# A change to a kernel

A Trainium2 kernel in raw Bass. Each change is traced through the code before it is run; then its result is given, and at the end why.

## The inputs

From the reference program:

~~~python
kernel_name = 'mk_sandwich_d2_jaxref_r8_4eff46'
~~~

The reference program's inputs, by name, type and shape:

~~~text
L0_attn_x: float32 [2, 512, 512]
L0_attn_codes_attn: int32 [4, 512, 512]
L0_attn_scales_attn: float32 [4, 512, 8]
L0_attn_codes_gu: int32 [2, 1792, 512]
L0_attn_scales_gu: float32 [2, 1792, 8]
L0_attn_codes_down: int32 [512, 1792]
L0_attn_scales_down: float32 [512, 28]
L0_attn_lora_A_h: float32 [6, 16, 512]
L0_attn_lora_A_down: float32 [16, 1792]
L0_attn_lora_B_attn: float32 [4, 512, 16]
L0_attn_lora_B_gu: float32 [2, 1792, 16]
L0_attn_lora_B_down: float32 [512, 16]
L0_ffn_W_base: float32 [512, 512]
L0_ffn_b_base: float32 [512]
L0_ffn_W_router: float32 [8, 512]
L0_ffn_b_router: float32 [8]
L0_ffn_lora_A: float32 [8, 512, 16]
L0_ffn_lora_B: float32 [8, 16, 512]
L1_attn_Wqkv: float32 [512, 544]
L1_attn_Wo: float32 [512, 512]
L1_ffn_W_gate: float32 [512, 8]
L1_ffn_b_gate: float32 [8]
L1_ffn_W_e: float32 [8, 512, 512]
L1_ffn_b_e: float32 [8, 512]
~~~

## The kernel

This version passes the check below. Parts that the changes do not touch are left out, as marked.

~~~python
from contextlib import ExitStack
import concourse.bass as bass
from concourse import mybir
F32 = mybir.dt.float32
F16 = mybir.dt.float16
BF16 = mybir.dt.bfloat16
I32 = mybir.dt.int32
U32 = mybir.dt.uint32
ALU = mybir.AluOpType
ACT = mybir.ActivationFunctionType
AX_X = mybir.AxisListType.X
P = 128
T = 1024
TT = T // P
D = 512
KC = D // P
HF = T // 512
INTER = 1792
OC = INTER // P
HEADS, HD = 32, 16
NE = 8
R = 16
WSCALE = 256.0
EPS = 1e-5
# ... lines 25 to 33 left out
N_ATTN, N_GU, N_DOWN = 8, 14, 7
N_HU = N_ATTN + N_GU + N_DOWN
# ... lines 36 to 40 left out
class Ring:
    def __init__(self, sem, name, slots, keys):
        self.slots = slots
        self.n = len(slots)
        self.index = {k: i for i, k in enumerate(keys)}
        assert len(self.index) == len(keys)
        self.full_sems = [sem(f"{name}_full{s}") for s in range(self.n)]
        self.free_sems = [sem(f"{name}_free{s}") for s in range(self.n)]
    def at(self, key):
        return self.slots[self.index[key] % self.n]
    def full(self, key):
        return self.full_sems[self.index[key] % self.n]
    def free(self, key):
        return self.free_sems[self.index[key] % self.n]
    def wait_free(self, eng, key):
        use = self.index[key] // self.n
        if use:
            eng.wait_ge(self.free(key), use)
    def wait_full(self, eng, key):
        eng.wait_ge(self.full(key), self.index[key] // self.n + 1)
    def wait_read(self, eng, key):
        eng.wait_ge(self.free(key), self.index[key] // self.n + 1)
    def wait_all_free(self, eng):
        total = len(self.index)
        for s in range(self.n):
            uses = (total - s + self.n - 1) // self.n
            if uses:
                eng.wait_ge(self.free_sems[s], uses)
def sandwich(nc, I, out):
    ctx = ExitStack()
    with ctx:
        sems = {}
        def S(name):
            if name not in sems:
                sems[name] = ctx.enter_context(nc.semaphore(name))
            return sems[name]
        ARENA = 207 * 1024
        arena = ctx.enter_context(nc.sbuf_tensor("arena", [P, ARENA // 4], F32))
        K = 1024
        def at(offset, cols, dt=F32):
            size = cols * {F32: 4, I32: 4, U32: 4, F16: 2, BF16: 2}[dt]
            assert offset % 4 == 0 and size % 4 == 0 and offset + size <= ARENA, (offset, size)
            v = arena[:, offset // 4:(offset + size) // 4]
            return v if dt == F32 else v.bitcast(dt)
        def grid(offset, a, b, dt=F32):
            return at(offset, a * b, dt).rearrange("p (a b) -> p a b", a=a)
# ... lines 87 to 90 left out
        XT = [grid(16 * K, KC, T, F16), grid(24 * K, KC, T, F16)]
# ... lines 92 to 99 left out
        MSUM = grid(104 * K, KC, D)
        PB = grid(132 * K, 4, 1024)
        NB = grid(148 * K, 2, 1024)
        LN_ = grid(156 * K, 3, 1024)
# ... lines 104 to 116 stand in the diff
        QW = [grid(o, KC, D, F16), grid(o + 4 * K, KC, D, F16)]
        o += 8 * K
        WOW = [grid(o, KC, D, F16), grid(o + 4 * K, KC, D, F16)]
        o += 8 * K
        BE = at(o, NE * D, F16)
# ... lines 122 to 129 left out
        KW = [grid(o, KC, P, F16), grid(o + K, KC, P, F16)]
        o += 2 * K
        VW = [grid(o, KC, HD, F16), grid(o + KC * HD * 2, KC, HD, F16)]
# ... lines 133 to 147 left out
        ONES = at(o, P, F16)
# ... lines 149 to 162 left out
        MV = {(s, w): small(2, 2) for s in "ABCD" for w in "xy"}
        SD = {(s, w): small(2, 1) for s in "ABCD" for w in "xy"}
        RS = {(s, w): small(2, 1) for s in "ABCD" for w in "xy"}
        NM = {(s, w): small(2, 1) for s in "ABCD" for w in "xy"}
# ... lines 167 to 173 left out
        GS = small(TT, NE)
        LT = small(NE, NE)
        CMP = small(2, NE * NE)
        QX = [grid(32 * K + 32 * K * b, HEADS, 512, F16) for b in range(HF)]
        ATTN = grid(96 * K, TT, D)
        Q16 = [grid(112 * K, KC, T, F16), grid(120 * K, KC, T, F16)]
        K16 = [at(128 * K, T, F16), at(130 * K, T, F16)]
        KX = at(201 * K, T, F16)
        V1 = grid(152 * K, TT, 32)
# ... lines 183 to 191 stand in the diff
        j_hf = [(j, hf) for j in range(KC) for hf in range(HF)]
        main = [("T", tt) for tt in range(TT)] + [("m", *t) for t in j_hf] + [("o", *t) for t in j_hf]
        for oc in range(OC):
            for hf in range(HF):
# ... lines 196 to 198 left out
        ring_d = Ring(S, "down", banks(0, 2), range(TT))
# ... lines 200 to 202 left out
        for s in range(STEPS_B):
            small_tiles += [("TC", s - 6)] if 0 <= s - 6 < TT else []
# ... lines 205 to 212 stand in the diff
        ring_max = Ring(S, "max", banks(0, 2), max_tiles)
        score_tiles = [(b, hg, j, hp) for b in range(HF) for hg in range(8) for j in range(4) for hp in range(2)]
# ... lines 215 to 228 stand in the diff
                  ("be0", I["b_e"][:, 0:2048], 2048, BE[:, 0:2048]), ("be1", I["b_e"][:, 2048:4096], 2048, BE[:, 2048:4096])]
# ... lines 230 to 235 stand in the diff
                                  ("a_down", 0, LA["down"], INTER), ("b_q", 0, LA_N + LB["qk"], D),
                                  ("b_k", R, LA_N + LB["qk"], D), ("b_v", 0, LA_N + LB["v"], D),
                                  ("b_o", 0, LA_N + LB["o"], D), ("b_down", 0, LA_N + LB["down"], D)):
            lora_loads.append((name, row, lambda p, col=col, n=n: L32[p:p + R, col:col + n]))
# ... lines 240 to 251 left out
        def flat(v):
            return v.rearrange("p a b -> p (a b)") if len(v.shape) == 3 else v
# ... lines 254 to 266 left out
        q_dram = [nc.dram_tensor(f"q_half{i}", (D, T), F16, kind="Internal").ap() for i in range(2)]
        k_dram = [nc.dram_tensor(f"k_half{i}", (HD, T), F16, kind="Internal").ap() for i in range(2)]
# ... lines 269 to 271 left out
        def _(sp):
# ... lines 273 to 308 left out
            for g in range(4):
                for name, row, dst in lora_loads:
                    sp.dma_start(dst(32 * g + row), I[name]).then_inc(S("lora_in"), 16)
            for n in range(2, N_HU - 1):
                load_half_unit(n)
            sp.wait_ge(S("h_low"), OC * HF)
            for h in range(2):
                sp.dma_start(X[:, 4 * h:4 * h + 4, :], I["x"][:, 4 * h:4 * h + 4, :]).then_inc(S(f"x_again{h}"), 16)
# ... lines 317 to 354 stand in the diff
                    sp.dma_start(m_dram[:, P * tt:P * tt + P], MROW[0:HEADS, P * tt:P * tt + P]).then_inc(S("m_out"), 16)
# ... lines 356 to 368 stand in the diff
            sp.wait_ge(S("out"), 16 * TT)
        @block.gpsimd
        def _(pool):
            nc.gpsimd.memset(L32[:, 0:LA_N], 0.0).then_inc(S("lora_zero_a"), 1)
            def scaled(n):
# ... lines 374 to 376 left out
                dst = MSUM[:, 2 * n:2 * n + 2, :] if n < 2 else v
# ... lines 378 to 381 left out
            def low(n):
                pool.wait_ge(S("w_high"), n - 3)
                nc.gpsimd.tensor_tensor(hu_weight(n, 1), PB[:, n % 4, :].rearrange("p (k o) -> p k o", k=2),
                                        hu_weight(n, 0), ALU.subtract).then_inc(S("w_low"), 1)
# ... lines 386 to 399 left out
                    nc.gpsimd.affine_select(out=MASKK, in_=MASKK, compare_op=ALU.is_ge, fill=NEG, base=0,
                                            pattern=[[1, P]], channel_multiplier=-1).then_inc(S("masks"), 1)
# ... lines 402 to 408 stand in the diff
                act.wait_ge(S(s + "y_stat"), 4 * tt + 2)
                nc.scalar.activation(SD[s, "y"][:, tt % 2, :], MV[s, "y"][:, tt % 2, 1:2], ACT.Sqrt, bias=eps).then_inc(S(s + "y_sd"), 1)
                act.wait_ge(S(s + "y_stat"), 4 * tt + 4)
                if tt >= 2:
                    act.wait_ge(S(s + "x_new"), tt - 1)
                nc.scalar.activation(out_tile, src, ACT.Identity, bias=NM[s, "y"][:, tt % 2, :],
                                     scale=RS[s, "y"][:, tt % 2, :]).then_inc(sig, 1)
            def ln_in_sd(s, tt):
                act.wait_ge(S(s + "x_stat"), 4 * tt + 2)
                nc.scalar.activation(SD[s, "x"][:, tt % 2, :], MV[s, "x"][:, tt % 2, 1:2], ACT.Sqrt, bias=EPS).then_inc(S(s + "x_sd"), 1)
            def ln_in(s, tt, xn, ring, key):
                act.wait_ge(S(s + "x_stat"), 4 * tt + 4)
                if tt >= 2:
                    ring.wait_full(act, key(tt - 2))
                nc.scalar.activation(xn[:, tt % 2, :], X[:, tt, :], ACT.Identity, bias=NM[s, "x"][:, tt % 2, :],
                                     scale=RS[s, "x"][:, tt % 2, :]).then_inc(S(s + "xn"), 1)
            def high(dst, src, scale, sig):
                nc.scalar.activation(dst, src, ACT.Copy, scale=scale).then_inc(sig, 1)
            def t_high(s, tt, ring, key):
                ring.wait_full(act, key)
                high(XT[0][:, :, P * tt:P * tt + P], ring.at(key).rearrange("p (k t) -> p k t", k=KC), 1.0, S(s + "t_high"))
# ... lines 430 to 466 left out
            for n in range(STEPS_A):
# ... lines 468 to 474 left out
                for kind, j, hf in taken_at.get(n, []):
                    key = (kind, j, hf)
                    tokens = slice(512 * hf, 512 * hf + 512)
# ... lines 478 to 482 left out
                    else:
                        i = j * HF + hf
                        if i >= 2:
                            ring_main.wait_read(act, ("u", (i - 2) // HF, (i - 2) % HF))
                        nc.scalar.activation(SG[:, i % 2, :], ring_main.at(key), ACT.Silu,
                                             scale=1 / WSCALE).then_inc(ring_main.free(key), 1)
                        ring_main.wait_read(act, ("u", j, hf))
# ... lines 490 to 500 stand in the diff
                    ring_s.wait_full(act, ("H", t))
                    high(HWT[:, t % 2, 0:P], ring_s.at(("H", t))[:, 0:P], 1.0, S("hw_high"))
                if 0 <= s - 6 < TT:
                    t_high("C", s - 6, ring_s, ("TC", s - 6))
# ... lines 505 to 518 left out
                if 0 <= s - 2 < TT:
                    t = s - 2
                    ring_s.wait_full(act, ("r", t))
                    if t >= 2:
# ... lines 523 to 541 stand in the diff
                                     ACT.Copy, scale=-1.0).then_inc(ring_max.free((tt, "t")), 1)
            def probs(b, hg, j):
# ... lines 544 to 551 left out
                for hp in range(2):
                    ring_sc.wait_full(act, (b, hg, j, hp))
                    nc.scalar.activation(PT4[:, i % 2, 2 * hp:2 * hp + 2, 0:w], ring_sc.at((b, hg, j, hp))[:, :, 0:w],
                                         ACT.Exp).then_inc(ring_sc.free((b, hg, j, hp)), 1)
            for tt in range(4):
                minus_max(tt)
            for b in range(HF):
# ... lines 559 to 572 stand in the diff
                if 0 <= t < TT:
                    ring_tail.wait_full(act, ("w", t))
# ... lines 575 to 605 stand in the diff
            V = nc.vector
            def stats(s, w, tt, src):
                i = tt % 2
                done = S(s + w + "_stat")
                V.bn_stats(STAT[s, w][:, i, :], src).then_inc(done, 1)
                dve.wait_ge(done, 4 * tt + 1)
                V.bn_aggr(MV[s, w][:, i, :], STAT[s, w][:, i, :]).then_inc(done, 1)
                dve.wait_ge(S(s + w + "_sd"), tt + 1)
                V.reciprocal(RS[s, w][:, i, :], SD[s, w][:, i, :]).then_inc(done, 1)
                dve.wait_ge(done, 4 * tt + 3)
                V.scalar_tensor_tensor(out=NM[s, w][:, i, :], in0=MV[s, w][:, i, 0:1], scalar=-1.0, in1=RS[s, w][:, i, :],
                                       op0=ALU.mult, op1=ALU.mult).then_inc(done, 1)
            def add_residual(s, tt, yn):
                V.tensor_tensor(X[:, tt, :], X[:, tt, :], yn[:, tt % 2, :], ALU.add).then_inc(S(s + "x_new"), 1)
                dve.wait_ge(S(s + "x_new"), tt + 1)
            def low(dst, src, scale, hi, sig):
                V.scalar_tensor_tensor(out=dst, in0=src, scalar=scale, in1=hi, op0=ALU.mult,
                                       op1=ALU.subtract).then_inc(sig, 1)
            def t_low(s, tt, ring, key):
                cols_ = slice(P * tt, P * tt + P)
                dve.wait_ge(S(s + "t_high"), tt + 1)
                low(XT[1][:, :, cols_], ring.at(key).rearrange("p (k t) -> p k t", k=KC), 1.0,
                    XT[0][:, :, cols_], ring.free(key))
# ... lines 629 to 661 left out
            for n in range(STEPS_A):
# ... lines 663 to 671 left out
                for kind, j, hf in taken_at.get(n, []):
                    key = (kind, j, hf)
                    tokens = slice(512 * hf, 512 * hf + 512)
# ... lines 675 to 681 left out
                    else:
# ... lines 683 to 687 left out
                        V.scalar_tensor_tensor(out=HFULL[:, i % 2, :], in0=ring_main.at(u), scalar=1 / WSCALE,
                                               in1=SG[:, i % 2, :], op0=ALU.mult, op1=ALU.mult).then_inc(ring_main.free(u), 1)
                        dve.wait_ge(S("h_high"), i + 1)
                        V.tensor_tensor(H16[1][:, j, tokens], HFULL[:, i % 2, :], H16[0][:, j, tokens],
                                        ALU.subtract).then_inc(S("h_low"), 1)
            def piece_low(i):
# ... lines 694 to 704 stand in the diff
                def done(ins):
                    count[0] += 1
                    ins.then_inc(S("sparse"), 1)
                    dve.wait_ge(S("sparse"), count[0])
                ring_s.wait_read(dve, ("r", t))
# ... lines 710 to 728 left out
            for s in range(STEPS_B):
# ... lines 730 to 747 left out
                if 0 <= t < TT:
                    ring_b.wait_full(dve, t)
                    stats("B", "y", t, ring_b.at(t))
# ... lines 751 to 767 stand in the diff
                                ALU.max).then_inc(ring_max.free((tt, h)), 1)
            def sums(b, hg):
                i = b * 8 + hg
                ring_pv.wait_full(dve, ("pv", b, hg))
                if i >= 2:
                    ring_pv.wait_full(dve, ("pt", *groups[i - 2]))
                V.tensor_copy(OT[:, i % 2, :], ring_pv.at(("pv", b, hg))).then_inc(ring_pv.free(("pv", b, hg)), 1)
# ... lines 775 to 789 left out
            for b in range(HF):
                for hg in range(8):
# ... lines 792 to 797 left out
                    if b:
# ... lines 799 to 804 stand in the diff
            def gate(tt):
                count = [6 * tt]
                def done(ins):
                    count[0] += 1
# ... lines 809 to 817 left out
                ring_tail.wait_read(dve, ("z", tt))
# ... lines 819 to 821 left out
                done(V.tensor_tensor(a, a, b_, ALU.add))
# ... lines 823 to 834 stand in the diff
                if 0 <= t < TT:
                    ring_tail.wait_full(dve, ("w", t))
                    stats("C", "y", t, ring_tail.at(("w", t)))
# ... lines 838 to 865 stand in the diff
            mm = nc.tensor.matmul
            def transposes(ring, key, src):
# ... lines 868 to 871 left out
            def product(dst, lhs, rhs, more=()):
                pairs = [(l[a], r[b]) for l, r in zip(lhs, rhs) for a, b in ((0, 0), (0, 1), (1, 0))]
                pairs += list(more)
                for i, (l, r) in enumerate(pairs):
                    ins = mm(dst, l, r, start=(i == 0), stop=(i == len(pairs) - 1))
                return ins
            def halves(w, k, c):
                return w[0][:, k, c], w[1][:, k, c]
# ... lines 880 to 906 left out
            for n in range(STEPS_A):
                if 4 <= n < N_HU:
                    lora(n)
                for kind, j, hf in taken_at.get(n, []):
# ... lines 911 to 930 left out
                    else:
# ... lines 932 to 936 left out
                        for g, what in enumerate("gu"):
# ... lines 938 to 940 left out
                            product(ring_main.at(key), [halves(GUW[c], k, w) for k in range(KC)],
                                    [halves(X1T, k, tokens) for k in range(KC)]).then_inc(ring_main.full(key), 1)
            ring_main.wait_all_free(pe)
# ... lines 944 to 949 stand in the diff
                    transposes(ring_s, ("TC", s - 6), XN_C[:, (s - 6) % 2, :])
                if 0 <= s - 2 < TT:
                    pe.wait_ge(S("Bxn"), s - 1)
                    transposes(ring_s, ("TB", s - 2), XN_B[:, (s - 2) % 2, :])
                if s < TT:
                    tile = slice(P * s, P * s + P)
                    ring_d.wait_free(pe, s)
                    dst = ring_d.at(s)
# ... lines 958 to 960 left out
                    for k in range(KC):
                        for half in range(2):
                            mm(dst[:, P * k:P * k + P], X1T[half][:, k, tile], I256, start=False, stop=False,
                               skip_group_check=True)
                    mm(dst, *pairs[-1], start=False, stop=True).then_inc(ring_d.full(s), 1)
                t = s - 2
# ... lines 967 to 973 stand in the diff
                            [halves(RW, k, slice(0, RN)) for k in range(KC)]).then_inc(ring_s.full(("r", t)), 1)
                    ring_b.wait_free(pe, t)
                    dst = ring_b.at(t)
# ... lines 977 to 988 left out
                if 0 <= t < TT:
                    ring_s.wait_read(pe, ("H", t))
                    dst = ring_b.at(t)
                    hi, lo = HWT[:, t % 2, 0:P], HWT[:, t % 2, P:2 * P]
# ... lines 993 to 1016 stand in the diff
                key = (tt, h)
# ... lines 1018 to 1053 left out
            def turn(b, hg):
                key = ("pt", b, hg)
                i = b * 8 + hg
                ring_pv.wait_free(pe, key)
                ring_pv.wait_read(pe, ("pv", b, hg))
                for qt in range(4):
# ... lines 1060 to 1074 stand in the diff
                else:
                    pe.wait_ge(S("m_in1"), 64)
# ... lines 1077 to 1093 left out
            ring_sc.wait_all_free(pe)
            ring_pv.wait_all_free(pe)
            for s in range(STEPS_D):
                if s < TT:
                    transposes(ring_tail, ("aT", s), ATTN[:, s, :])
                if 0 <= s - 3 < TT:
                    t = s - 3
                    pe.wait_ge(S("Dxn"), t + 1)
                    transposes(ring_tail, ("TD", t), XN_B[:, t % 2, :])
                t = s - 1
                if 0 <= t < TT:
                    key = ("w", t)
                    ring_tail.wait_read(pe, ("aT", t))
# ... lines 1107 to 1112 stand in the diff
                    ring_tail.wait_read(pe, ("TD", t))
# ... lines 1114 to 1127 stand in the diff
    rows, width = src.shape
    return bass.AP(tensor=src.tensor, offset=src.offset, ap=[list(src.ap[0]), [0, n], list(src.ap[1])])
def repeat(src, n):
# ... lines 1131 to 1159 left out
    alibi_q = np.zeros((16, HEADS, 512), np.float16)
    for i, s in ((0, s_hi), (3, s_lo)):
        s = s.astype(np.float64)[:, None]
        alibi_q[i] = s
        alibi_q[i + 1] = -s * pos
        alibi_q[i + 2] = -s * pos - alibi_q[i + 1].astype(np.float64)
    alibi_k = np.zeros((16, T), np.float16)
    alibi_k[0] = alibi_k[3] = np.tile(pos, HF)
    alibi_k[[1, 2, 4, 5, 6]] = 1.0
# ... lines 1169 to 1193 left out
        "before": np.tile(np.tril(np.ones((NE, NE), np.float32), -1).reshape(1, -1), (P, 1)),
# ... lines 1195 to 1208 left out
~~~

## The check

Each version is built for the chip and then run in the instruction-level simulator with its race detector on. The run must end, and the outputs must be finite and agree with the reference within bounds. A version can fail by a data race, a semaphore race, a deadlock, NaN or inf, wrong values, a read of memory that it has not written, or a refusal by the build. The simulator fills memory that was never written with NaN and refuses most reads of bytes that still belong to an earlier tile.

## Change 1, to the kernel above

~~~diff
--- before.py
+++ after.py
@@ -104,13 +104,14 @@
         CODES = grid(168 * K, 2, 1024, I32)
         SC = grid(176 * K, 2, 1024)
         L16 = at(184 * K, LA_N + LB_N, F16)
-        STAGE = grid(132 * K, 2, 2048)
+        STAGE = [at(132 * K, 2048), at(140 * K, 2048)]
         PT4 = at(132 * K, 4096).rearrange("p (s h t) -> p s h t", s=2, h=4)
         XN_C = grid(132 * K, 2, D)
         YN_B = grid(136 * K, 2, D)
         XN_B = grid(148 * K, 2, D)
         YN = grid(152 * K, 2, D)
         OT = grid(148 * K, 2, D)
+        STAGE_E = [at(156 * K, 2048), at(164 * K, 2048)]
         o = 156 * K
         BW = [grid(o, KC, D, F16), grid(o + 4 * K, KC, D, F16)]
         o += 8 * K
@@ -183,9 +184,10 @@
         MX = grid(153 * K, TT, HEADS)
         MROW = at(154 * K, T, F16)
         RDEN = grid(128 * K, 2, 16)
-        EW = [[grid(32 * K + 8 * K * s + 4 * K * h, KC, D, F16) for h in range(2)] for s in range(2)]
-        YACC = grid(48 * K, TT, D)
-        YE = grid(64 * K, 2, D)
+        EW = [[grid((o + 4 * h) * K, KC, D, F16) for h in range(2)] for o in (112, 120, 32, 40, 48, 56, 64, 72)]
+        YACC = grid(80 * K, 2, D)
+        YE = grid(84 * K, 2, D)
+        YZ = grid(88 * K, 2, D)
         psum = ctx.enter_context(nc.psum_tensor("psum", [P, 8, 512], F32))
         def banks(first, count, each=1):
             return [psum[:, i, :] if each == 1 else psum[:, i:i + each, :] for i in range(first, first + count * each, each)]
@@ -205,8 +207,10 @@
             small_tiles += [("TB", s - 2), ("r", s - 2)] if 0 <= s - 2 < TT else []
             small_tiles += [("H", s - 3)] if 0 <= s - 3 < TT else []
         ring_s = Ring(S, "small", banks(6, 2), small_tiles)
-        ring_p = Ring(S, "proj", banks(0, 4), [("k", 0), ("k", 1)] + [("v", tt) for tt in range(TT)]
-                      + [("q", j, hf) for hf in range(HF) for j in range(KC)])
+        proj = [[("k", b)] + [("v", 4 * b + i) for i in range(4)] + [("q", j, b) for j in range(KC)] for b in range(HF)]
+        ring_p = Ring(S, "proj", banks(0, 2), proj[0] + proj[1])
+        proj_split = [key for p in proj for key in p if key[0] != "v"]
+        proj_at = {TT + 2: proj[0][:5], TT + 3: proj[0][5:7], TT + 4: proj[0][7:]}
         max_tiles = []
         for tt in range(TT):
             max_tiles += [(tt, h) for h in range(HEADS)] + [(tt, "t")]
@@ -215,14 +219,15 @@
         ring_sc = Ring(S, "score", banks(2, 2, 2), score_tiles)
         groups = [(b, hg) for b in range(HF) for hg in range(8)]
         ring_pv = Ring(S, "pv", banks(6, 2), [k for g in groups for k in (("pv", *g), ("pt", *g))])
-        STEPS_D = TT + 3
+        STEPS_D = TT + 4
         tail = []
         for s in range(STEPS_D):
             tail += [("aT", s)] if s < TT else []
+            tail += [("TD", s - 3)] if 0 <= s - 3 < TT else []
             tail += [("w", s - 1)] if 0 <= s - 1 < TT else []
-            tail += [("TD", s - 3), ("z", s - 3)] if 0 <= s - 3 < TT else []
-        tail += [("e", e, tt) for e in range(NE) for tt in range(TT)]
-        ring_tail = Ring(S, "tail", banks(0, 6), tail)
+            tail += [("e", e, s - 4) for e in range(NE)] if 0 <= s - 4 else []
+            tail += [("z", s - 3)] if 0 <= s - 3 < TT else []
+        ring_tail = Ring(S, "tail", banks(0, 8), tail)
         pieces = [("base", I["w_base"], KC * D, BW), ("router", I["w_rl"], KC * RN, RW), ("lorab", I["lora_b"], D, LBW),
                   ("bias", I["b_base"], D, BB), ("q", I["w_q"], KC * D, QW), ("k", I["w_k"], KC * P, KW),
                   ("v", I["w_v"], KC * HD, VW), ("wo", I["w_o"], KC * D, WOW), ("gate", I["w_gate"], KC * NE, GW),
@@ -230,6 +235,14 @@
         pieces += [(f"e{e}", I["w_e"][e], KC * D, EW[e % 2]) for e in range(NE)]
         piece_at = {p[0]: i for i, p in enumerate(pieces)}
         NW = len(pieces) - NE
+        N_FIRST = 4
+        def stage(i):
+            if i >= NW:
+                q = i - NW
+                return STAGE_E[q % 2], S(f"stage_e{q % 2}"), q // 2 + 1, i - 2 if q >= 2 else None
+            if i >= N_FIRST:
+                return STAGE[1], S("stage1"), N_FIRST // 2 + i - N_FIRST + 1, i - 1
+            return STAGE[i % 2], S(f"stage{i % 2}"), i // 2 + 1, i - 2 if i >= 2 else None
         lora_loads = []
         for name, row, col, n in (("a_q", 0, LA["qk"], D), ("a_k", R, LA["qk"], D), ("a_v", 0, LA["v"], D),
                                   ("a_o", 0, LA["o"], D), ("a_g", 0, LA["gu"], D), ("a_u", R, LA["gu"], D),
@@ -317,38 +330,40 @@
             load_half_unit(N_HU - 1)
             def load_piece(i):
                 name, src, n, _ = pieces[i]
-                if i < 2:
-                    sp.wait_ge(S("w_low"), N_HU - 4)
+                slot, loaded, _, previous = stage(i)
+                if previous is None:
+                    if i < NW:
+                        sp.wait_ge(S("w_low"), N_HU - 4)
                 else:
-                    sp.wait_ge(S("piece"), i - 1)
-                sp.dma_start(STAGE[:, i % 2, 0:n], src).then_inc(S(f"stage{i % 2}"), 16)
+                    sp.wait_ge(S("piece"), previous + 1)
+                sp.dma_start(slot[:, 0:n], src).then_inc(loaded, 16)
             for i in range(NW):
                 load_piece(i)
             with nc.allow_non_contiguous_dma(reason="rows of 1 KiB"):
-                sp.wait_ge(S("qx_zero"), 2)
-                sp.wait_ge(S("v1_zero"), 1)
                 for b in range(HF):
-                    sp.dma_start(QX[b][0:16], I["alibi_q"]).then_inc(S("qx_const"), 16)
-                sp.dma_start(KX[0:16], I["alibi_k"]).then_inc(S("qx_const"), 16)
-                for b in range(HF):
+                    tokens = slice(512 * b, 512 * b + 512)
                     ring_p.wait_read(sp, ("k", b))
                     for half in range(2):
-                        sp.dma_start(k_dram[half][:, 512 * b:512 * b + 512],
-                                     K16[half][0:16, 512 * b:512 * b + 512]).then_inc(S("k_out"), 16)
-                sp.wait_ge(S("k_out"), 64)
-                for row, half in ((16, 0), (32, 0), (48, 1), (64, 1)):
-                    sp.dma_start(KX[row:row + 16], k_dram[half]).then_inc(S("kx"), 16)
-                for b in range(HF):
+                        sp.dma_start(k_dram[half][:, tokens], K16[half][0:HD, tokens]).then_inc(S(f"qk_out{b}"), 16)
                     for j in range(KC):
                         ring_p.wait_read(sp, ("q", j, b))
                         for half in range(2):
-                            sp.dma_start(q_dram[half][P * j:P * j + P, 512 * b:512 * b + 512],
-                                         Q16[half][:, j, 512 * b:512 * b + 512]).then_inc(S(f"q_out{b}"), 16)
-                    sp.wait_ge(S(f"q_out{b}"), 16 * 2 * KC)
+                            sp.dma_start(q_dram[half][P * j:P * j + P, tokens],
+                                         Q16[half][:, j, tokens]).then_inc(S(f"qk_out{b}"), 16)
+                    sp.wait_ge(S("qx_zero"), b + 1)
+                    sp.dma_start(QX[b][0:16], I["alibi_q"]).then_inc(S(f"qx{b}"), 16)
+                    if b == 0:
+                        sp.wait_ge(S("kx_zero"), 1)
+                        sp.dma_start(KX[0:16], I["alibi_k"]).then_inc(S(f"qx{b}"), 16)
+                    sp.wait_ge(S(f"qk_out{b}"), 16 * (2 + 2 * KC))
+                    for row, half in ((16, 0), (32, 0), (48, 1), (64, 1)):
+                        sp.dma_start(KX[row:row + 16, tokens], k_dram[half][:, tokens]).then_inc(S(f"qx{b}"), 16)
                     for j in range(KC):
                         for row, half in ((16, 1), (32, 0), (48, 0), (64, 1)):
-                            src = q_dram[half][P * j:P * j + P, 512 * b:512 * b + 512].rearrange("(h d) t -> d h t", d=HD)
+                            src = q_dram[half][P * j:P * j + P, tokens].rearrange("(h d) t -> d h t", d=HD)
                             sp.dma_start(QX[b][row:row + 16, 8 * j:8 * j + 8, :], src).then_inc(S(f"qx{b}"), 16)
+                load_piece(NW)
+                load_piece(NW + 1)
                 for tt in range(TT):
                     b, qt = tt // 4, tt % 4
                     ring_max.wait_read(sp, (tt, "t"))
@@ -356,13 +371,8 @@
                     sp.wait_ge(S("m_out"), 16 * (tt + 1))
                     sp.dma_start(QX[b][6:7, :, P * qt:P * qt + P],
                                  m_dram[:, P * tt:P * tt + P].rearrange("(a h) t -> a h t", a=1)).then_inc(S(f"m_in{b}"), 16)
-            ring_pv.wait_full(sp, ("pv", HF - 1, 7))
-            for e in range(NE):
-                i = NW + e
-                name, src, n, _ = pieces[i]
-                if e >= 2:
-                    sp.wait_ge(S("piece"), i - 1)
-                sp.dma_start(STAGE[:, i % 2, 0:n], src).then_inc(S(f"stage{i % 2}"), 16)
+            for i in range(NW + 2, NW + NE):
+                load_piece(i)
             for tt in range(TT):
                 sp.wait_ge(S("Dx_new"), tt + 1)
                 sp.dma_start(out[:, tt, :], X[:, tt, :]).then_inc(S("out"), 16)
@@ -402,7 +412,7 @@
             ring_d.wait_full(pool, TT - 1)
             for b in range(HF):
                 nc.gpsimd.memset(at(32 * K + 32 * K * b, 8192)[64:128, :], 0.0).then_inc(S("qx_zero"), 1)
-            nc.gpsimd.memset(at(201 * K, 512)[64:128, :], 0.0).then_inc(S("v1_zero"), 1)
+            nc.gpsimd.memset(at(201 * K, 512)[64:128, :], 0.0).then_inc(S("kx_zero"), 1)
         @block.scalar
         def _(act):
             def ln_out(s, tt, src, eps, out_tile, sig):
@@ -490,11 +500,23 @@
                         high(H16[0][:, j, tokens], HFULL[:, i % 2, :], 1.0, S("h_high"))
             def piece_high(i):
                 name, src, n, dst = pieces[i]
-                act.wait_ge(S(f"stage{i % 2}"), 16 * (i // 2 + 1))
+                slot, loaded, count, _ = stage(i)
+                act.wait_ge(loaded, 16 * count)
                 d = flat(dst[0]) if isinstance(dst, list) else dst
-                high(d, STAGE[:, i % 2, 0:n], WSCALE, S("piece_high"))
-            for i in range(NW):
+                high(d, slot[:, 0:n], WSCALE, S("piece_high"))
+            for i in range(N_FIRST):
                 piece_high(i)
+            def take_projection(key):
+                ring_p.wait_full(act, key)
+                if key[0] == "v":
+                    if key[1] == 0:
+                        act.wait_ge(S("v1_ones"), 2)
+                    nc.scalar.activation(V1[:, key[1], 0:HD], ring_p.at(key)[:, 0:HD], ACT.Copy,
+                                         scale=1 / WSCALE).then_inc(ring_p.free(key), 1)
+                elif key[0] == "k":
+                    high(K16[0][:, 512 * key[1]:512 * key[1] + 512], ring_p.at(key), HD ** -0.5 / WSCALE, S("proj_high"))
+                else:
+                    high(Q16[0][:, key[1], 512 * key[2]:512 * key[2] + 512], ring_p.at(key), 1 / WSCALE, S("proj_high"))
             for s in range(STEPS_B):
                 if 0 <= s - 4 < TT:
                     t = s - 4
@@ -523,19 +545,12 @@
                         act.wait_ge(S("hw"), t - 1)
                     nc.scalar.activation(RSB[:, t % 2, :], ring_s.at(("r", t))[:, 0:RN], ACT.Copy,
                                          scale=1 / WSCALE).then_inc(ring_s.free(("r", t)), 1)
-            for b in range(HF):
-                ring_p.wait_full(act, ("k", b))
-                high(K16[0][:, 512 * b:512 * b + 512], ring_p.at(("k", b)), HD ** -0.5 / WSCALE, S("k_high"))
-            for tt in range(TT):
-                ring_p.wait_full(act, ("v", tt))
-                if tt == 0:
-                    act.wait_ge(S("v1_ones"), 2)
-                nc.scalar.activation(V1[:, tt, 0:HD], ring_p.at(("v", tt))[:, 0:HD], ACT.Copy,
-                                     scale=1 / WSCALE).then_inc(ring_p.free(("v", tt)), 1)
-            for b in range(HF):
-                for j in range(KC):
-                    ring_p.wait_full(act, ("q", j, b))
-                    high(Q16[0][:, j, 512 * b:512 * b + 512], ring_p.at(("q", j, b)), 1 / WSCALE, S("q_high"))
+                if 2 <= s < 2 + NW - N_FIRST:
+                    piece_high(N_FIRST + s - 2)
+                for key in proj_at.get(s, []):
+                    take_projection(key)
+            for key in proj[1]:
+                take_projection(key)
             def minus_max(tt):
                 ring_max.wait_full(act, (tt, "t"))
                 nc.scalar.activation(MROW[0:HEADS, P * tt:P * tt + P], ring_max.at((tt, "t"))[0:HEADS, 0:P],
@@ -559,14 +574,33 @@
                 for hg in range(8):
                     for j in range(4):
                         probs(b, hg, j)
+                    if b == 1 and hg < NE - 2:
+                        if hg == 0:
+                            act.wait_ge(S("qk_out0"), 16 * (2 + 2 * KC))
+                            act.wait_ge(S("qk_out1"), 16 * (2 + 2 * KC))
+                        if hg == 2:
+                            ring_sc.wait_full(act, (0, 7, 3, 1))
+                        piece_high(NW + hg)
                     if b == 0 and hg % 2 == 1:
                         minus_max(4 + hg // 2)
             def a_high(tt):
                 ring_tail.wait_full(act, ("aT", tt))
                 high(XT[0][:, :, P * tt:P * tt + P], ring_tail.at(("aT", tt)).rearrange("p (k t) -> p k t", k=KC), 1.0, S("a_high"))
+            def last_ln(tt):
+                act.wait_ge(S("Dy_stat"), 4 * tt + 2)
+                nc.scalar.activation(SD["D", "y"][:, tt % 2, :], MV["D", "y"][:, tt % 2, 1:2], ACT.Sqrt, bias=EPS).then_inc(S("Dy_sd"), 1)
+                act.wait_ge(S("Dy_stat"), 4 * tt + 4)
+                if tt >= 2:
+                    act.wait_ge(S("Dx_new"), tt - 1)
+                nc.scalar.activation(YZ[:, tt % 2, :], YACC[:, tt % 2, :], ACT.Identity, bias=NM["D", "y"][:, tt % 2, :],
+                                     scale=RS["D", "y"][:, tt % 2, :]).then_inc(S("Dyn"), 1)
             for s in range(STEPS_D):
                 if s < TT:
                     a_high(s)
+                if s < 2:
+                    if s == 0:
+                        ring_sc.wait_full(act, (1, 7, 3, 1))
+                    piece_high(NW + NE - 2 + s)
                 if 0 <= s - 3 < TT:
                     t_high("D", s - 3, ring_tail, ("TD", s - 3))
                 t = s - 2
@@ -575,31 +609,20 @@
                     ln_out("C", t, ring_tail.at(("w", t)), EPS * WSCALE ** 2, YN[:, t % 2, :], ring_tail.free(("w", t)))
                     ln_in_sd("D", t)
                     ln_in("D", t, XN_B, ring_tail, lambda i: ("TD", i))
-            def last_ln(tt):
-                act.wait_ge(S("Dy_stat"), 4 * tt + 2)
-                nc.scalar.activation(SD["D", "y"][:, tt % 2, :], MV["D", "y"][:, tt % 2, 1:2], ACT.Sqrt, bias=EPS).then_inc(S("Dy_sd"), 1)
-                act.wait_ge(S("Dy_stat"), 4 * tt + 4)
-                if tt >= 2:
-                    act.wait_ge(S("Dx_new"), tt - 1)
-                nc.scalar.activation(YN[:, tt % 2, :], YACC[:, tt, :], ACT.Identity, bias=NM["D", "y"][:, tt % 2, :],
-                                     scale=RS["D", "y"][:, tt % 2, :]).then_inc(S("Dyn"), 1)
-            piece_high(NW)
-            for e in range(NE):
-                for tt in range(TT):
-                    i = (e - 1) * TT + tt
-                    if tt == 2 and e + 1 < NE:
-                        if e >= 1:
-                            ring_tail.wait_full(act, ("e", e - 1, TT - 1))
-                        piece_high(NW + e + 1)
-                    ring_tail.wait_full(act, ("e", e, tt))
+                t = s - 4
+                for e in range(NE if t >= 0 else 0):
+                    i = t * (NE - 1) + e - 1
                     if e == 0:
-                        act.wait_ge(S("gates"), tt + 1)
-                    if e >= 1 and i >= 2:
+                        act.wait_ge(S("gates"), t + 1)
+                        if t >= 2:
+                            act.wait_ge(S("Dyn"), t - 1)
+                    elif i >= 2:
                         act.wait_ge(S("acc"), i - 1)
-                    nc.scalar.activation(YACC[:, tt, :] if e == 0 else YE[:, i % 2, :], ring_tail.at(("e", e, tt)),
-                                         ACT.Relu, scale=GS[:, tt, e:e + 1]).then_inc(ring_tail.free(("e", e, tt)), 1)
-                    if e == NE - 1 and tt:
-                        last_ln(tt - 1)
+                    ring_tail.wait_full(act, ("e", e, t))
+                    nc.scalar.activation(YE[:, i % 2, :] if e else YACC[:, t % 2, :], ring_tail.at(("e", e, t)),
+                                         ACT.Relu, scale=GS[:, t, e:e + 1]).then_inc(ring_tail.free(("e", e, t)), 1)
+                    if e == 2 and t:
+                        last_ln(t - 1)
             last_ln(TT - 1)
         @block.vector
         def _(dve):
@@ -694,11 +717,20 @@
                 name, src, n, dst = pieces[i]
                 dve.wait_ge(S("piece_high"), i + 1)
                 if isinstance(dst, list):
-                    low(flat(dst[1]), STAGE[:, i % 2, 0:n], WSCALE, flat(dst[0]), S("piece"))
+                    low(flat(dst[1]), stage(i)[0][:, 0:n], WSCALE, flat(dst[0]), S("piece"))
                 else:
-                    low(dst[32:64, :], STAGE[32:64, i % 2, 0:n], WSCALE, dst[32:64, :], S("piece"))
-            for i in range(NW):
+                    low(dst[32:64, :], stage(i)[0][32:64, 0:n], WSCALE, dst[32:64, :], S("piece"))
+            for i in range(N_FIRST):
                 piece_low(i)
+            def split_projection(key):
+                i = proj_split.index(key)
+                dve.wait_ge(S("proj_high"), i + 1)
+                if key[0] == "k":
+                    c = slice(512 * key[1], 512 * key[1] + 512)
+                    low(K16[1][:, c], ring_p.at(key), HD ** -0.5 / WSCALE, K16[0][:, c], ring_p.free(key))
+                else:
+                    c = slice(512 * key[2], 512 * key[2] + 512)
+                    low(Q16[1][:, key[1], c], ring_p.at(key), 1 / WSCALE, Q16[0][:, key[1], c], ring_p.free(key))
             def sparsemax(t):
                 z, zs, f, tau, w = (ZB[:, i, :] for i in range(5))
                 count = [8 * t]
@@ -751,17 +783,17 @@
                     ring_b.wait_read(dve, t)
                     add_residual("B", t, YN_B)
                     stats("C", "x", t, X[:, t, :])
-            for b in range(HF):
-                cols_ = slice(512 * b, 512 * b + 512)
-                dve.wait_ge(S("k_high"), b + 1)
-                low(K16[1][:, cols_], ring_p.at(("k", b)), HD ** -0.5 / WSCALE, K16[0][:, cols_], ring_p.free(("k", b)))
-            V.memset(V1[:, :, HD:HD + 1], 1.0).then_inc(S("v1_ones"), 1)
-            V.memset(V1[:, :, HD + 1:32], 0.0).then_inc(S("v1_ones"), 1)
-            for b in range(HF):
-                cols_ = slice(512 * b, 512 * b + 512)
-                for j in range(KC):
-                    dve.wait_ge(S("q_high"), KC * b + j + 1)
-                    low(Q16[1][:, j, cols_], ring_p.at(("q", j, b)), 1 / WSCALE, Q16[0][:, j, cols_], ring_p.free(("q", j, b)))
+                if 2 <= s < 2 + NW - N_FIRST:
+                    piece_low(N_FIRST + s - 2)
+                if s == TT + 1:
+                    V.memset(V1[:, :, HD:HD + 1], 1.0).then_inc(S("v1_ones"), 1)
+                    V.memset(V1[:, :, HD + 1:32], 0.0).then_inc(S("v1_ones"), 1)
+                for key in proj_at.get(s, []):
+                    if key[0] != "v":
+                        split_projection(key)
+            for key in proj[1]:
+                if key[0] != "v":
+                    split_projection(key)
             def row_max(tt, h):
                 ring_max.wait_full(dve, (tt, h))
                 V.tensor_reduce(MX[:, tt, h:h + 1], ring_max.at((tt, h))[:, 0:P * (tt % 4 + 1)], AX_X,
@@ -799,6 +831,8 @@
                         sums(*groups[i - 1])
                     if i >= 2:
                         divide(*groups[i - 2])
+                    if b == 1 and hg < NE - 2:
+                        piece_low(NW + hg)
             sums(*groups[-1])
             divide(*groups[-2])
             divide(*groups[-1])
@@ -823,12 +857,19 @@
                 done(V.tensor_reduce(rank, a, AX_X, ALU.add))
                 done(V.tensor_scalar(GS[:, tt, :], rank, 1.5, 0.5 / WSCALE, ALU.is_lt, ALU.mult))
                 V.tensor_copy(rank, GS[:, tt, :]).then_inc(S("gates"), 1)
+            def last(tt):
+                dve.wait_ge(S("acc"), (NE - 1) * (tt + 1))
+                stats("D", "y", tt, YACC[:, tt % 2, :])
+                dve.wait_ge(S("Dyn"), tt + 1)
+                add_residual("D", tt, YZ)
             for s in range(STEPS_D):
                 if s < TT:
                     cols_ = slice(P * s, P * s + P)
                     dve.wait_ge(S("a_high"), s + 1)
                     low(XT[1][:, :, cols_], ring_tail.at(("aT", s)).rearrange("p (k t) -> p k t", k=KC), 1.0,
                         XT[0][:, :, cols_], ring_tail.free(("aT", s)))
+                if s < 2:
+                    piece_low(NW + NE - 2 + s)
                 if 0 <= s - 3 < TT:
                     t_low("D", s - 3, ring_tail, ("TD", s - 3))
                 t = s - 2
@@ -838,28 +879,20 @@
                     ring_tail.wait_read(dve, ("w", t))
                     add_residual("C", t, YN)
                     stats("D", "x", t, X[:, t, :])
+                t = s - 4
+                for e in range(NE if t >= 0 else 0):
+                    if e:
+                        i = t * (NE - 1) + e - 1
+                        ring_tail.wait_read(dve, ("e", e, t))
+                        if e == 1:
+                            ring_tail.wait_read(dve, ("e", 0, t))
+                        else:
+                            dve.wait_ge(S("acc"), i)
+                        V.tensor_tensor(YACC[:, t % 2, :], YACC[:, t % 2, :], YE[:, i % 2, :], ALU.add).then_inc(S("acc"), 1)
+                    if e == 2 and t:
+                        last(t - 1)
                 if 0 <= s - 3 < TT:
                     gate(s - 3)
-            def last(tt):
-                dve.wait_ge(S("acc"), TT * (NE - 2) + tt + 1)
-                stats("D", "y", tt, YACC[:, tt, :])
-                dve.wait_ge(S("Dyn"), tt + 1)
-                add_residual("D", tt, YN)
-            piece_low(NW)
-            for e in range(NE):
-                for tt in range(TT):
-                    if tt == 2 and e + 1 < NE:
-                        piece_low(NW + e + 1)
-                    if e:
-                        i = (e - 1) * TT + tt
-                        ring_tail.wait_read(dve, ("e", e, tt))
-                        if e == 1:
-                            ring_tail.wait_read(dve, ("e", 0, tt))
-                        else:
-                            dve.wait_ge(S("acc"), i - TT + 1)
-                        V.tensor_tensor(YACC[:, tt, :], YACC[:, tt, :], YE[:, i % 2, :], ALU.add).then_inc(S("acc"), 1)
-                    if e == NE - 1 and tt:
-                        last(tt - 1)
             last(TT - 1)
         @block.tensor
         def _(pe):
@@ -944,6 +977,18 @@
             ring_lora.wait_all_free(pe)
             weights_ready(N_HU - 1)
             pe.wait_ge(S("h_low"), OC * HF)
+            def project(key):
+                ring_p.wait_free(pe, key)
+                if key[0] == "v":
+                    dst, w, x = ring_p.at(key)[:, 0:HD], (VW, slice(0, HD)), slice(P * key[1], P * key[1] + P)
+                elif key[0] == "k":
+                    dst, w, x = ring_p.at(key), (KW, slice(0, P)), slice(512 * key[1], 512 * key[1] + 512)
+                else:
+                    dst, w, x = ring_p.at(key), (QW, slice(P * key[1], P * key[1] + P)), slice(512 * key[2], 512 * key[2] + 512)
+                ws = [halves(w[0], k, w[1]) for k in range(KC)]
+                xs = [halves(XT, k, x) for k in range(KC)]
+                lhs, rhs = (xs, ws) if key[0] == "v" else (ws, xs)
+                product(dst, lhs, rhs).then_inc(ring_p.full(key), 1)
             for s in range(STEPS_B):
                 if 0 <= s - 6 < TT:
                     pe.wait_ge(S("Cxn"), s - 5)
@@ -967,7 +1012,7 @@
                 if 0 <= t < TT:
                     tile = slice(P * t, P * t + P)
                     if t == 0:
-                        pe.wait_ge(S("piece"), NW)
+                        pe.wait_ge(S("piece"), N_FIRST)
                     ring_s.wait_read(pe, ("TB", t))
                     ring_s.wait_free(pe, ("r", t))
                     product(ring_s.at(("r", t))[:, 0:RN], [halves(XT, k, tile) for k in range(KC)],
@@ -993,24 +1038,18 @@
                     mm(dst, hi, LBW[0], start=False, stop=False)
                     mm(dst, hi, LBW[1], start=False, stop=False)
                     mm(dst, lo, LBW[0], start=False, stop=True).then_inc(ring_b.full(t), 1)
-            ring_d.wait_all_free(pe)
+                if s in proj_at:
+                    if s == TT + 2:
+                        ring_d.wait_all_free(pe)
+                        pe.wait_ge(S("piece"), NW)
+                        for t in range(4):
+                            ring_s.wait_read(pe, ("TC", t))
+                    for key in proj_at[s]:
+                        project(key)
             ring_b.wait_all_free(pe)
             ring_s.wait_all_free(pe)
-            for b in range(HF):
-                key = ("k", b)
-                product(ring_p.at(key), [halves(KW, k, slice(0, P)) for k in range(KC)],
-                        [halves(XT, k, slice(512 * b, 512 * b + 512)) for k in range(KC)]).then_inc(ring_p.full(key), 1)
-            for tt in range(TT):
-                key = ("v", tt)
-                ring_p.wait_free(pe, key)
-                product(ring_p.at(key)[:, 0:HD], [halves(XT, k, slice(P * tt, P * tt + P)) for k in range(KC)],
-                        [halves(VW, k, slice(0, HD)) for k in range(KC)]).then_inc(ring_p.full(key), 1)
-            for b in range(HF):
-                for j in range(KC):
-                    key = ("q", j, b)
-                    ring_p.wait_free(pe, key)
-                    product(ring_p.at(key), [halves(QW, k, slice(P * j, P * j + P)) for k in range(KC)],
-                            [halves(XT, k, slice(512 * b, 512 * b + 512)) for k in range(KC)]).then_inc(ring_p.full(key), 1)
+            for key in proj[1]:
+                project(key)
             ring_p.wait_all_free(pe)
             def max_scores(tt, h):
                 b, qt = tt // 4, tt % 4
@@ -1060,15 +1099,12 @@
                     ins = nc.tensor.transpose(ring_pv.at(key)[:, P * qt:P * qt + P], OT[:, i % 2, P * qt:P * qt + P], IDF)
                 ins.then_inc(ring_pv.full(key), 1)
             pe.wait_ge(S("masks"), 3)
-            pe.wait_ge(S("v1_zero"), 1)
-            pe.wait_ge(S("kx"), 64)
-            pe.wait_ge(S("qx_const"), 48)
-            pe.wait_ge(S("qx0"), 16 * 16)
+            pe.wait_ge(S("qx0"), 16 * (2 + 4 + 4 * KC))
             for tt in range(4):
                 for h in range(HEADS):
                     max_scores(tt, h)
                 max_transpose(tt)
-            pe.wait_ge(S("qx1"), 16 * 16)
+            pe.wait_ge(S("qx1"), 16 * (1 + 4 + 4 * KC))
             for b in range(HF):
                 if b == 0:
                     pe.wait_ge(S("m_in0"), 64)
@@ -1107,6 +1143,15 @@
                     ring_tail.wait_free(pe, key)
                     product(ring_tail.at(key), [halves(XT, k, slice(P * t, P * t + P)) for k in range(KC)],
                             [halves(WOW, k, slice(0, D)) for k in range(KC)]).then_inc(ring_tail.full(key), 1)
+                t = s - 4
+                if t == 0:
+                    pe.wait_ge(S("piece"), NW + NE)
+                for e in range(NE if t >= 0 else 0):
+                    key = ("e", e, t)
+                    ring_tail.wait_free(pe, key)
+                    product(ring_tail.at(key), [halves(XT, k, slice(P * t, P * t + P)) for k in range(KC)],
+                            [halves(EW[e], k, slice(0, D)) for k in range(KC)],
+                            [(ONES, BE[:, D * e:D * e + D])]).then_inc(ring_tail.full(key), 1)
                 t = s - 3
                 if 0 <= t < TT:
                     key = ("z", t)
@@ -1114,14 +1159,6 @@
                     ring_tail.wait_free(pe, key)
                     product(ring_tail.at(key)[:, 0:NE], [halves(XT, k, slice(P * t, P * t + P)) for k in range(KC)],
                             [halves(GW, k, slice(0, NE)) for k in range(KC)]).then_inc(ring_tail.full(key), 1)
-            for e in range(NE):
-                pe.wait_ge(S("piece"), NW + e + 1)
-                for tt in range(TT):
-                    key = ("e", e, tt)
-                    ring_tail.wait_free(pe, key)
-                    product(ring_tail.at(key), [halves(XT, k, slice(P * tt, P * tt + P)) for k in range(KC)],
-                            [halves(EW[e % 2], k, slice(0, D)) for k in range(KC)],
-                            [(ONES, BE[:, D * e:D * e + D])]).then_inc(ring_tail.full(key), 1)
 def broadcast(src, n):
     if len(src.shape) == 1:
         src = src.rearrange("(a o) -> a o", a=1)
~~~

### Trace

1. The diff in order.
- STAGE becomes two 8 KiB slots at 132 and 140 KiB. STAGE_E adds 156 and 164 KiB.
- EW becomes eight slots at 112, 120, 32, 40, 48, 56, 64, 72 KiB. YACC, YE and YZ sit at 80, 84 and 88 KiB.
- ring_p drops to banks 0-1, with block-ordered keys and `proj_at`.
- STEPS_D is 12. The tail ring takes eight banks, with e tiles inside the steps.
- `stage(i)` and N_FIRST appear, with semaphores stage0/1 and stage_e0/e1.
- SP: `load_piece`, semaphores qk_out and qx, early loads of NW and NW+1.
- Pool: `kx_zero`.
- ACT and DVE: pieces spread over phase B and attention; projections, expert work and last LN moved.
- PE: `project`, new waits on qx0/qx1, experts read `EW[e]`.

2. Are the stage counts right? Pieces 0 and 2 use STAGE[0] with counts 1 and 2. Pieces 1 and 3 use STAGE[1] with counts 1 and 2. Piece 4 gets 2+4-4+1 = 3, previous 3, so SP waits for `piece` >= 4, which DVE posts after reading the slot. Expert q=2 waits for `piece` >= NW+1. No two loads on one semaphore are in flight together, as the Trainium skill's DMA page asks (one semaphore per in-flight slot).

3. Does staging in phase B hit live tiles? XN_C (132-136) and YN_B (136-140) lie in STAGE[0], last used by piece 2. ACT's first LN output into YN_B waits for `By_stat`, which DVE posts after `piece_low(3)`. Pieces 4 and up use 140-148 only, where no printed phase-B tile lies. This closes.

4. Early projections: at s=10 PE waits for `ring_d.wait_all_free`, `piece` >= NW and the TC 0-3 reads. Pieces past 3 run one per step from s=2, `2 <= s < 2 + NW - N_FIRST`, and the printed piece names give about eleven, so the last is near s=8. The keys k0, v0..v3 alternate banks 0 and 1. ACT takes each in the same order, DVE splits k and q in `proj_split` order, and v1_ones is posted at DVE step 9. After step 12 the block-1 keys wait for all ring_s reads. No cycle appears in the printed lines.

5. QX and KX: qx0 counts alibi_q, alibi_k, four KX rows and 16 Q loads: 22 increments, matching 2+4+4*KC = 22. qx1 counts 1+4+16 = 21, which matches. `qk_out{b}` gets 2+8 increments, waited in full before the read-back from DRAM. KX's second half has columns 512-1023, while block-0 scores use the first block. `kx_zero` is waited before KX rows are loaded, and the zeroed rows 64:128 precede row 64 of the load. This closes.

6. STAGE_E at 156-172 lies over BW (156-164) and QW (164-172). The first expert load has no `piece` wait. Can it land under a read? SP issues it after `ring_p.wait_read(sp, ("q", j, b))` for every j and b. The last one, (3,1), follows DVE's split, ACT's high and PE's last q product; BW was used earlier on PE. That wait closes it.

7. Expert weights, writer side. The new slot table has eight entries:
`EW = [[grid((o + 4 * h) * K, ...) ...] for o in (112, 120, 32, 40, 48, 56, 64, 72)]`.
The pieces line stands as context, unchanged:
`pieces += [(f"e{e}", I["w_e"][e], KC * D, EW[e % 2]) for e in range(NE)]`.
`piece_high` and `piece_low` take `dst` from `pieces[i]`. Thus e=0 writes EW[0] (112-120), e=1 writes EW[1] (120-128), e=2 writes EW[0] again, and finally e=6 leaves EW[0] and e=7 leaves EW[1]. Does any other printed line write w_e into EW[2..7]? None does.

8. Reader side. PE waits for `pe.wait_ge(S("piece"), NW + NE)` before t=0, then uses `halves(EW[e], k, slice(0, D))`. For e=0 the bytes are expert 6's weights; for e=1 they are expert 7's. For e=2 the bytes are 32-40 KiB, which is QX[0]; e=7 reads 72-80 KiB, inside QX[1]. Every expert from 0 to 7 gets the wrong matrix, even 6 and 7, since those are read from EW[6] and EW[7].

9. Would this show as a race or NaN first? The rewrite of EW[0] by e2 follows `piece` >= NW+1 through the stage load, so DVE's piece_low(NW) is done. QX was written by pool zeroes (partitions 64-127) and the DMAs (rows 0-79); all were waited on by PE through qx0, qx1, m_in0 and m_in1. The bytes are initialised, finite fp16 values at raw addresses in one arena, so no tile ownership check is evident. The products stay finite in fp32, and the last LN adds EPS before Sqrt. What comes out is finite.

10. Hazards on 112-128: `act.wait_ge(S("qk_out0"), 160)` and the same for qk_out1 cover Q16's DMA reads before piece_high(NW). YACC, YE and YZ over QX[1] are first written after the experts' matmuls, after attention. The ACT index i = 7t+e-1 waits for `acc` >= i-1 before reusing YE, and DVE waits for `acc` >= i before each later add. DVE's `last(t-1)` waits for 7t, already reached. YACC reuse waits for `Dyn` >= t-1, and the YZ write waits for `Dx_new`. All of these close.

11. Tail ring order: at s the list is aT, TD, w, the eight e tiles, z, and PE issues the same order. Banks 0-7 are entered after `ring_sc.wait_all_free` and `ring_pv.wait_all_free`. ACT's `last_ln(t-1)` at e=2 needs Dy_stat, which DVE posts at its own e=2 after the add for e=2; ACT issued that Relu already. No cycle.

12. Weighing: staging, projection and tail orders close on printed waits. The mismatch between destinations `EW[e % 2]` and reads `EW[e]` is certain on every schedule, raises no race, and feeds all eight expert products with other data. The forecast is finite outputs that disagree with the reference.

Verdict before the run: it gives wrong values (chance of passing: 3 in 100).

### Result

The version deadlocked.

~~~text
DeadlockException: Deadlock detected!
simulate(): machine quiescent with 34 timeline(s) still parked — deadlock:
  core 0 I-10284: parked on SemWait { wait: SyncWait { sync_type: semaphore, id: 96, ant_name: Some("barrier_Pool_Activation_PE_DVE_SP_gather"), wait_mode: sem_ge_imm, wait_value: Some(4), wait_reg: None }, receive_overhead_ns: 8 }
  core 0 I-2046: parked on SemWait { wait: SyncWait { sync_type: semaphore, id: 147, ant_name: Some("tail_full3"), wait_mode: sem_ge_imm, wait_value: Some(3), wait_reg: None }, receive_overhead_ns: 8 }
  core 0 I-388: parked on SemWait { wait: SyncWait { sync_type: semaphore, id: 191, ant_name: Some("Dx_new"), wait_mode: sem_ge_imm, wait_value: Some(1), wait_reg: None }, receive_overhead_ns: 0 }
  core 0 I-4542: parked on SemWait { wait: SyncWait { sync_type: semaphore, id: 155, ant_name: Some("tail_free3"), wait_mode: sem_ge_imm, wait_value: Some(3), wait_reg: None }, receive_overhead_ns: 11 }
  core 0 I-9268: parked on SemWait { wait: SyncWait { sync_type: semaphore, id: 155, ant_name: Some("tail_free3"), wait_mode: sem_ge_imm, wait_value: Some(2), wait_reg: None }, receive_overhead_ns: 29 }
[cut]
~~~

## Trying a fix

The printed part of the message, which is cut, fits one cycle over slot 3 of `ring_tail`. Counting `tail`, that slot holds ("aT", 2) at index 3, ("w", 3) at 11 and ("e", 7, 0) at 19. PE's `wait_free` for e7 parks on tail_free3 >= 2, the release of w3. That comes from ACT's `ln_out` at step 5, but ACT parks in step 4 on tail_full3 >= 3, and DVE on tail_free3 >= 3, both for e7. SP's Dx_new >= 1 only follows. The added e line after w set it off. A repair must let w's consumers run before its slot returns; w after e does so within eight banks, in list and PE alike. Steps 7 and 8 found the second fault, `EW[e % 2]`; mended too.

~~~diff
--- before.py
+++ after.py
@@ -225,6 +225,6 @@
             tail += [("aT", s)] if s < TT else []
             tail += [("TD", s - 3)] if 0 <= s - 3 < TT else []
+            tail += [("e", e, s - 4) for e in range(NE)] if 0 <= s - 4 else []
             tail += [("w", s - 1)] if 0 <= s - 1 < TT else []
-            tail += [("e", e, s - 4) for e in range(NE)] if 0 <= s - 4 else []
             tail += [("z", s - 3)] if 0 <= s - 3 < TT else []
         ring_tail = Ring(S, "tail", banks(0, 8), tail)
@@ -233,5 +233,5 @@
                   ("v", I["w_v"], KC * HD, VW), ("wo", I["w_o"], KC * D, WOW), ("gate", I["w_gate"], KC * NE, GW),
                   ("be0", I["b_e"][:, 0:2048], 2048, BE[:, 0:2048]), ("be1", I["b_e"][:, 2048:4096], 2048, BE[:, 2048:4096])]
-        pieces += [(f"e{e}", I["w_e"][e], KC * D, EW[e % 2]) for e in range(NE)]
+        pieces += [(f"e{e}", I["w_e"][e], KC * D, EW[e]) for e in range(NE)]
         piece_at = {p[0]: i for i, p in enumerate(pieces)}
         NW = len(pieces) - NE
@@ -1137,11 +1137,4 @@
                     pe.wait_ge(S("Dxn"), t + 1)
                     transposes(ring_tail, ("TD", t), XN_B[:, t % 2, :])
-                t = s - 1
-                if 0 <= t < TT:
-                    key = ("w", t)
-                    ring_tail.wait_read(pe, ("aT", t))
-                    ring_tail.wait_free(pe, key)
-                    product(ring_tail.at(key), [halves(XT, k, slice(P * t, P * t + P)) for k in range(KC)],
-                            [halves(WOW, k, slice(0, D)) for k in range(KC)]).then_inc(ring_tail.full(key), 1)
                 t = s - 4
                 if t == 0:
@@ -1153,4 +1146,11 @@
                             [halves(EW[e], k, slice(0, D)) for k in range(KC)],
                             [(ONES, BE[:, D * e:D * e + D])]).then_inc(ring_tail.full(key), 1)
+                t = s - 1
+                if 0 <= t < TT:
+                    key = ("w", t)
+                    ring_tail.wait_read(pe, ("aT", t))
+                    ring_tail.wait_free(pe, key)
+                    product(ring_tail.at(key), [halves(XT, k, slice(P * t, P * t + P)) for k in range(KC)],
+                            [halves(WOW, k, slice(0, D)) for k in range(KC)]).then_inc(ring_tail.full(key), 1)
                 t = s - 3
                 if 0 <= t < TT:
~~~

In full steps 5 to 7, e4 reuses the previous w's slot and e5 the previous z's. ACT frees that w before its expert loop, and DVE frees that z at the end of the step before. At step 4, e4 takes w2's slot, released before ACT's e0; the last steps also close. Experts now fill eight slots: the QX[0] and QX[1] overwrites follow the last score waits. The left-out layout of 112-128 KiB in phase B is the main remaining risk. Chance of passing: 83 in 100.

The patched version passed the check.

The pass confirms that the reordered ring drains and that the outputs agree with the reference; the patched version was not run on a chip. The patch cures both faults and keeps the pipelined tail. It gives up w's place ahead of the experts: PE's w product now queues behind them, and ("w", 3) waits for e0's bank. The `EW[e]` hunk was not tested alone.

## Why change 1 failed

The rule comes from the code: an in-order engine must not wait for a tile whose bank it frees only later. Before the change no expert tile stood inside the steps: at most four tiles entered the ring per step, and the experts followed once every w had been consumed. These are plain semaphore waits, so a chip would hang as well.

The second rule is that a writer and its reader index a buffer alike. With two slots, `e % 2` stood on both sides.

The trace in hindsight. Step 11 went wrong: "aT, TD, w, the eight e tiles, z, and PE issues the same order ... No cycle." It checked that the list and PE agree, but assumed that this suffices. It never numbered the keys modulo 8 or compared each reuse with the consumer's step.

Step 10's ACT and DVE `acc` reasoning holds but covers only YE and YACC, not the banks.

Steps 7 and 8 found a separate, genuine mismatch: `EW[e % 2]` is written and `EW[e]` is read. The patched version has `EW[e]` in both places. Its wrong values never showed, because the first token tile did not get through all eight experts. Step 12 repeated the error of step 11 in saying that the tail orders close on printed waits, and so ranked a later fault as the first, although the deadlock is certain on every schedule.

To carry over. When work is moved inside a software-pipelined loop that shares a ring, number the keys through every step, the last ones included, and check that no release of a bank's previous tile stands behind a wait that needs the new one. A step that adds more tiles than the ring has banks must reuse a bank within that step, as w3 and e7 did here.
